# Graph attention over adjacency rows, twice, each with residual and normalisation

A Trainium2 kernel in raw Bass, and a series of changes to it. Each change is traced through the code, then its result is given.

The kernel works through the nodes in tiles of 128 rows. The tensor engine packs each adjacency row into codes in `ps_code`, the vector engine turns these into up to 40 neighbour columns, and pool gathers the key rows of the first 20 slots; entries beyond these are moved to other rows through the maps `to_spill` and `to_row`. In the first pass a `step` lists tile `t`, scores tile `t - 1` and finishes tile `t - 2` with the weighted sum in `ps_y`, the residual and the normalisation. Buffers with an index `b` alternate by tile, and each engine follows its own queue, ordered against the others only by semaphore counts and, within the vector engine, by `dve_chain`. A second pass repeats attention on the transformed rows, and when `flag` is set a dense path that redoes both passes runs in its place.

## The inputs

The reference program's inputs, by name, type and shape:

~~~text
x: float32 [8192, 128]
adj: int32 [8192, 8192]
L0_gnn_ks: float32 [8192, 128]
L1_gnn_W: float32 [128, 128]
L1_gnn_a: float32 [1, 4, 64]
~~~

## The kernel

This version passes the check below. Parts that the changes do not touch are left out, as marked.

~~~python
from contextlib import ExitStack
import concourse.bass as bass
from concourse import mybir
ALU = mybir.AluOpType
ACT = mybir.ActivationFunctionType
F32 = mybir.dt.float32
BF16 = mybir.dt.bfloat16
I32 = mybir.dt.int32
U32 = mybir.dt.uint32
AX = mybir.AxisListType.X
P = 128
PRIMARY = 20
SLOTS = 40
SPILL = SLOTS - PRIMARY
FOLD = 8
CHUNK = 64
MASKED = -9.0e15
LEAK = 0.2
EPS = 1e-5
def adj_resnorm_kernel(nc, x, adj, ks, W, a, out):
    N, D = x.shape
    H, HD = a.shape[1], a.shape[2] // 2
    TILES = N // P
    POS = N // FOLD
    NCH = POS // CHUNK
    ROW = D + H
    EXT = D + 2 * H
    wh_dram = nc.dram_tensor("wh_rows", (N, ROW), F32, kind="Internal").ap()
    x1_dram = nc.dram_tensor("x1_rows", (N, D), F32, kind="Internal").ap()
    dst_dram = nc.dram_tensor("dst_rows", (H, N), F32, kind="Internal").ap()
    GROUPS = N // 512
    x_v = x.rearrange("(t p) d -> p t d", p=P)
    with ExitStack() as ctx:
        def sb(name, shape, dt=F32):
            return ctx.enter_context(nc.sbuf_tensor(name, shape, dt))
        def bank(name):
            return ctx.enter_context(nc.psum_tensor(name, [P, 512], F32))
        def sem(name):
            return ctx.enter_context(nc.semaphore(name))
        adj_sb = sb("adj_sb", [P, 2, N], I32)
        hit = sb("hit", [P, 2, N], BF16)
        keys = sb("keys", [P, 2, PRIMARY + 1, ROW])
        weighed = sb("weighed", [P, PRIMARY + 1, D])
        prod = sb("prod", [P, 4, D])
        cand = sb("cand", [P, NCH * 8])
        codes = sb("codes", [P, SLOTS])
        code_int = sb("code_int", [P, SLOTS], I32)
        code_bits = sb("code_bits", [P, SLOTS], I32)
        code_pos_int = sb("code_pos_int", [P, SLOTS], I32)
        grid_bits = sb("grid_bits", [P, FOLD, SLOTS], I32)
        grid = sb("grid", [P, FOLD, SLOTS])
        cols = sb("cols", [P, 2, SLOTS])
        idx = sb("idx", [P, 2, PRIMARY + 1], U32)
        spill_end = sb("spill_end", [P, 2, 2])
        spill_n = sb("spill_n", [P, 1])
        spill_gt = sb("spill_gt", [P, SPILL])
# ... lines 57 to 130 left out
        S = {n: sem(n) for n in names}
# ... lines 132 to 135 left out
        T = {n: sem("second_" + n) for n in ("end_copied map_ready mapT_ready mapT_copied spread_ready back_ready e_ready "
# ... lines 137 to 148 left out
        def tiles_of(engine, step, first=4):
            with engine.Fori(0, (TILES - first) // 2) as q:
                for b in range(2):
                    step(q * 2 + (first + b), q + (first + b) // 2, b)
        def sparse(engine):
            engine.wait_ge(flag_ready, 1)
            return engine.value_load(flag[0:1, 0:1], min_val=0, max_val=1)
        def turns(engine, step):
            engine.sem_inc(settled, 1)
            with engine.Fori(0, GROUPS) as g:
                step(g)
        def dense_loads(sp):
            sp.dma_start(x_sb[:, :, :], ks.rearrange("(t p) d -> p t d", p=P)).then_inc(D0["values_in"], 16)
            with sp.Fori(0, TILES) as t:
                sp.wait_ge(D0["pass_done"], t + 1)
                sp.sem_inc(settled, 1)
                sp.dma_start(adj_row, adj[bass.ds(t * P, P), :]).then_inc(D0["adj_in"], 16)
                sp.dma_start(z[:, 0, :], x[bass.ds(t * P, P), :]).then_inc(D0["tile_in"], 16)
                sp.wait_ge(D0["wh_copied"], t + 2)
                sp.sem_inc(settled, 1)
                sp.dma_start(wh_dram[bass.ds(t * P, P), :], wh_sb[:, 0, 0:ROW]).then_inc(D0["stored"], 16)
                sp.dma_start(dst_dram[:, bass.ds(t * P, P)], dst_sb).then_inc(D0["stored"], 16)
                sp.dma_start(x1_dram[bass.ds(t * P, P), :], x1[:, 0, :]).then_inc(D0["stored"], 16)
                sp.wait_ge(D0["stored"], t * 48 + 48)
                sp.sem_inc(settled, 1)
            sp.wait_ge(D0["pass_done"], TILES + 1)
            sp.dma_start(x_sb[:, :, :], wh_dram[:, 0:D].rearrange("(t p) d -> p t d", p=P)).then_inc(D1["values_in"], 16)
            with sp.Fori(0, TILES) as t:
                for h in range(H):
                    sp.wait_ge(D1["pass_done"], t * H + h + 1)
                    sp.sem_inc(settled, 1)
                    if h == 0:
                        sp.dma_start(z[:, 0, :], x1_dram[bass.ds(t * P, P), :]).then_inc(D1["tile_in"], 16)
                    sp.dma_start(adj_row, adj[bass.ds(t * P, P), :]).then_inc(D1["adj_in"], 16)
                    sp.dma_start(key_row, dst_dram[h:h + 1, :].to_broadcast([P, N])).then_inc(D1["key_in"], 16)
                sp.wait_ge(D1["out_ready"], t + 2)
                sp.sem_inc(settled, 1)
                sp.dma_start(out[bass.ds(t * P, P), :], x1[:, 0, :]).then_inc(D1["stored"], 16)
                sp.wait_ge(D1["stored"], t * 16 + 16)
                sp.sem_inc(settled, 1)
            sp.wait_ge(D1["stored"], 16 * TILES)
        def dense_scalar(act):
            def turn(S, src, dst, m):
                act.wait_ge(S["turned"], m + 1)
                act.activation(blocks.rearrange("p a d -> p (a d)"), src, ACT.Copy).then_inc(S["block_ready"], 1)
                act.wait_ge(S["turned"], m + 2)
                act.activation(dst, ps_toT[:, :], ACT.Copy).then_inc(S["turned_copied"], 1)
            def exp_and_turn(S, n, base):
                act.wait_ge(S["neg_max_ready"], n + 2)
                act.activation(row, row, ACT.Exp, bias=neg_max[:, 0, :],
                               accum_out=rsum[:, 0, 0:1]).then_inc(S["prob_ready"], 1)
                act.wait_ge(S["prob_ready"], n + 2)
                def values_turn(g):
                    act.wait_ge(S["summed"], n * GROUPS + g + 1)
                    turn(S, row[:, bass.ds(g * 512, 512)], turned_sb.rearrange("p a d -> p (a d)"), n * GROUPS + g + base)
                turns(act, values_turn)
            def root(S, n):
                act.wait_ge(S["var_ready"], n + 2)
                act.activation(ln_var[:, :], mv[:, 0, 1:2], ACT.Ln, bias=eps_sb[:, :]).then_inc(act_chain, 1)
                act.wait_ge(act_chain, n + (TILES + 1 + (TILES if S is D1 else 0)))
                act.activation(rstd[:, 0, :], ln_var[:, :], ACT.Exp, scale=-0.5).then_inc(S["rstd_ready"], 1)
            act.wait_ge(D0["values_in"], 16)
            turns(act, lambda g: turn(D0, x_sb[:, bass.ds(g * 4, 4), :].rearrange("p a d -> p (a d)"),
                                      key_row[:, bass.ds(g * 512, 512)], g))
            with act.Fori(0, TILES) as t:
                act.wait_ge(D0["xT_ready"], t + 2)
                act.activation(x1T[:, :], ps_wh[:, 0:P], ACT.Copy).then_inc(D0["xT_copied"], 1)
                exp_and_turn(D0, t, GROUPS)
                root(D0, t)
                act.wait_ge(D0["x1T_ready"], t + 2)
                act.activation(x1T[:, :], ps_wh[:, 0:P], ACT.Copy).then_inc(D0["x1T_copied"], 1)
                act.wait_ge(D0["wh_ready"], t + 2)
                act.activation(src_all[:, bass.ds(t, 1), :].rearrange("p a h -> p (a h)"), ps_wh[:, ROW:EXT], ACT.Copy)
                act.activation(dst_sb, ps_xs[0:H, 0:P], ACT.Copy)
                act.activation(wh_sb[:, 0, 0:ROW], ps_wh[:, 0:ROW], ACT.Copy).then_inc(D0["wh_copied"], 1)
            with act.Fori(0, TILES) as t:
                for h in range(H):
                    exp_and_turn(D1, t * H + h, 0)
                act.wait_ge(D1["low_ready"], t + 2)
                act.activation(elu_exp[:, :], elu_low[:, :], ACT.Exp).then_inc(D1["exp_ready"], 1)
                root(D1, t)
        def dense_vector(dve, restart_chain, link, at):
            def softmax_and_sum(S, n):
                link(nc.vector.scalar_tensor_tensor(row, row, LEAK, row, ALU.mult, ALU.max))
                link(nc.vector.scalar_tensor_tensor(row, adj_row, 0.0, row, ALU.is_gt, ALU.mult))
                link(nc.vector.tensor_scalar(masked_row, adj_row, 0.0, MASKED, ALU.is_le, ALU.mult))
# ... lines 235 to 240 left out
                def add(g):
                    dve.wait_ge(S["summed"], n * GROUPS + g + 2)
                    nc.vector.tensor_tensor(acc, acc, ps_y[:, 0:D], ALU.add).then_inc(S["added"], 1)
                    dve.wait_ge(S["added"], n * GROUPS + g + 2)
                turns(dve, add)
            def norm(S, n, done):
                link(nc.vector.bn_stats(stats[:, :], z[:, 1, :]))
                nc.vector.bn_aggr(mv[:, 0, :], stats[:, :]).then_inc(S["var_ready"], 1)
                dve.wait_ge(S["rstd_ready"], n + 2)
                nc.vector.tensor_scalar(x1[:, 0, :], z[:, 1, :], mv[:, 0, 0:1], rstd[:, 0, :], ALU.subtract,
                                        ALU.mult).then_inc(done, 1)
            with dve.Fori(0, TILES) as t:
                restart_chain()
                def copy_scores(c):
                    dve.wait_ge(D0["scored"], t * GROUPS + c + 2)
                    nc.vector.tensor_copy(row[:, bass.ds(c * 512, 512)], ps_back[:, :]).then_inc(D0["score_copied"], 1)
                turns(dve, copy_scores)
                dve.wait_ge(D0["score_copied"], t * GROUPS + GROUPS + 1)
# ... lines 259 to 287 left out
        def dense_tensor(pe):
            mm = nc.tensor.matmul
            def turn(S, m):
                pe.wait_ge(S["block_ready"], m + 2)
                pe.wait_ge(S["turned_copied"], m + 1)
                for k in range(4):
                    last = nc.tensor.transpose(ps_toT[:, k * P:(k + 1) * P], blocks[:, k, :], ident[:, :])
                last.then_inc(S["turned"], 1)
            def sum_values(S, n, base):
                def group(g):
# ... lines 298 to 300 left out
                    for k in range(4):
                        last = mm(ps_y[:, 0:D], turned_sb[:, k, :],
                                  x_sb[:, bass.ds(g * 4 + k, 1), :].rearrange("p a d -> p (a d)"),
                                  start=(k == 0), stop=(k == 3))
                    last.then_inc(S["summed"], 1)
                turns(pe, group)
            turns(pe, lambda g: turn(D0, g))
# ... lines 308 to 313 left out
                def scores(c):
                    pe.wait_ge(D0["score_copied"], t * GROUPS + c + 1)
                    mm(ps_back[:, :], x1T[:, :], key_row[:, bass.ds(c * 512, 512)], start=True,
                       stop=True).then_inc(D0["scored"], 1)
# ... lines 318 to 321 left out
                pe.wait_ge(D0["x1T_copied"], t + 2)
                mm(ps_xs[0:H, 0:P], w_ext[:, D:ROW], x1T[:, :], start=True, stop=True)
                mm(ps_wh[:, 0:EXT], x1T[:, :], w_ext[:, :], start=True, stop=True).then_inc(D0["wh_ready"], 1)
            pe.wait_ge(D1["values_in"], 16)
            with pe.Fori(0, TILES) as t:
                for h in range(H):
                    sum_values(D1, t * H + h, 0)
        block = ctx.enter_context(nc.Block())
        @block.sync
        def _(sp):
            sp.dma_start(x_sb[:, :, :], x_v).then_inc(x_in, 16)
            sp.dma_start(w_ext[:, 0:D], W).then_inc(w_in, 16)
            sp.dma_start(a_sb, a.to_broadcast([P, H, 2 * HD])).then_inc(w_in, 16)
            def load_adj(t, b):
                sp.dma_start(adj_sb[:, b, :], adj[bass.ds(t * P, P), :]).then_inc(adj_in[b], 16)
            def store_wh(t, b):
                sp.wait_ge(wh_copied, t + 1)
                sp.dma_start(wh_dram[bass.ds(t * P, P), :], wh_sb[:, b, 0:ROW]).then_inc(stored[b], 16)
            load_adj(0, 0)
            load_adj(1, 1)
            def step(t, half, b):
                sp.wait_ge(hit_ready, t - 1)
                load_adj(t, b)
            step(2, 1, 0)
            step(3, 1, 1)
            def both(t, half, b):
                step(t, half, b)
                store_wh(t - 4, b)
            tiles_of(sp, both, 4)
            for t in range(TILES - 4, TILES):
                store_wh(t, t % 2)
            with sp.If(sparse(sp) == 0):
                def store_out(t, half, b):
                    sp.wait_ge(T["out_ready"], t + 1)
                    sp.dma_start(out[bass.ds(t * P, P), :], x1[:, b, :]).then_inc(out_stored[b], 16)
                tiles_of(sp, store_out, 0)
                for b in range(2):
                    sp.wait_ge(out_stored[b], 16 * (TILES // 2))
            with sp.Else():
                dense_loads(sp)
        @block.gpsimd
        def _(pool):
            nc.gpsimd.iota(pos_high[:, :], [[1, POS // 256]], base=0, channel_multiplier=0,
                           allow_small_or_imprecise_dtypes=True).then_inc(iotas, 1)
            nc.gpsimd.iota(pos_low[:, :], [[1, 256]], base=0, channel_multiplier=0,
                           allow_small_or_imprecise_dtypes=True).then_inc(iotas, 1)
            nc.gpsimd.iota(fold_base[:, :, :], [[POS, FOLD], [0, SLOTS]], base=1, channel_multiplier=0,
                           allow_small_or_imprecise_dtypes=True).then_inc(iotas, 1)
            nc.gpsimd.iota(pos_iota[:, :], [[1, P]], base=0, channel_multiplier=0,
                           allow_small_or_imprecise_dtypes=True).then_inc(iotas, 1)
            nc.gpsimd.iota(row_iota[:, :], [[0, 1]], base=0, channel_multiplier=1,
                           allow_small_or_imprecise_dtypes=True).then_inc(iotas, 1)
            def gather(t, half, b):
                pool.wait_ge(idx_ready, t + 1)
                if not isinstance(t, int) or t >= 2:
                    pool.wait_ge(weighted, t - 1)
                    pool.wait_ge(scored, t - 1)
                pool.sem_inc(settled, 1)
                for s in range(PRIMARY):
                    pool.indirect_dma_start(
                        out=keys[:, b, s, 0:D], out_offset=None, in_=ks,
                        in_offset=bass.IndirectOffsetOnAxis(ap=idx[:, b, s:s + 1], axis=0)).then_inc(gathered[b], 16)
                pool.wait_ge(spill_idx_ready, t + 1)
                pool.sem_inc(settled, 1)
                pool.indirect_dma_start(
                    out=keys[:, b, PRIMARY, 0:D], out_offset=None, in_=ks,
                    in_offset=bass.IndirectOffsetOnAxis(ap=idx[:, b, PRIMARY:PRIMARY + 1], axis=0)
                ).then_inc(spill_gathered[b], 16)
                nc.gpsimd.tensor_copy(idx_all[:, bass.ds(t, 1), :].rearrange("p a n -> p (a n)"), idx[:, b, :]).then_inc(idx_kept, 1)
            gather(0, 0, 0)
            gather(1, 0, 1)
            tiles_of(pool, gather, 2)
            with pool.If(sparse(pool) == 0):
                for b in range(2):
                    pool.wait_ge(stored[b], 16 * (TILES // 2))
                pool.wait_ge(idx_kept, TILES)
                pool.wait_ge(y_ready, TILES)
                def gather2(t, half, b):
                    nc.gpsimd.tensor_copy(idx[:, b, :], idx_all[:, bass.ds(t, 1), :].rearrange("p a n -> p (a n)")).then_inc(T["idx_copied"], 1)
                    pool.wait_ge(T["idx_copied"], t + 1)
                    if not isinstance(t, int) or t >= 2:
                        pool.wait_ge(T["y_ready"], t - 1)
                    pool.sem_inc(settled, 1)
                    for s in range(PRIMARY + 1):
                        pool.indirect_dma_start(
                            out=keys[:, b, s, :], out_offset=None, in_=wh_dram,
                            in_offset=bass.IndirectOffsetOnAxis(ap=idx[:, b, s:s + 1], axis=0)).then_inc(gathered2[b], 16)
                def gather2_free(t, half, b):
                    pool.wait_ge(gathered2[b], 336 * half)
                    gather2(t, half, b)
                gather2(0, 0, 0)
                gather2(1, 0, 1)
                tiles_of(pool, gather2_free, 2)
            with pool.Else():
                pool.wait_ge(flag_ready, 1)
        @block.scalar
        def _(act):
            act.preload_act_table_set("natural_log_exp_and_others")
            def hits(t, half, b):
                act.wait_ge(adj_in[b], half * 16 + 16)
                if not isinstance(t, int) or t >= 2:
                    act.wait_ge(packed, t - 1)
                act.activation(hit[:, b, :], adj_sb[:, b, :], ACT.Relu,
                               accum_out=edge_sum[:, bass.ds(t, 1)]).then_inc(hit_ready, 1)
            def root(t, half, b):
                act.wait_ge(var_ready, t + 1)
                act.activation(ln_var[:, :], mv[:, b, 1:2], ACT.Ln, bias=eps_sb[:, :]).then_inc(act_chain, 1)
                act.wait_ge(act_chain, t + 1)
                act.activation(rstd[:, b, :], ln_var[:, :], ACT.Exp, scale=-0.5).then_inc(rstd_ready, 1)
            def keep(t, half, b):
                act.wait_ge(x1_ready, t + 1)
                act.activation(x_sb[:, bass.ds(t, 1), :].rearrange("p a d -> p (a d)"), x1[:, b, :],
                               ACT.Copy).then_inc(x1_kept, 1)
                act.wait_ge(x1T_ready, t + 1)
                act.activation(x1T[:, :], ps_wh[:, 0:P], ACT.Copy).then_inc(x1T_copied, 1)
                act.wait_ge(wh_ready, t + 1)
                if not isinstance(t, int) or t >= 2:
                    act.wait_ge(stored[b], half * 16)
                act.activation(src_all[:, bass.ds(t, 1), :].rearrange("p a h -> p (a h)"), ps_wh[:, ROW:EXT], ACT.Copy)
                act.activation(wh_sb[:, b, 0:ROW], ps_wh[:, 0:ROW], ACT.Copy).then_inc(wh_copied, 1)
            def softmax(t, half, b):
                act.wait_ge(neg_max_ready, t + 1)
                act.activation(prob[:, b, 0, :], score[:, :], ACT.Exp, bias=neg_max[:, b, :],
                               accum_out=rsum[:, b, 0:1]).then_inc(prob_ready, 1)
            def copy_map(t, half, b):
                act.wait_ge(mapT_ready, t + 1)
                if not isinstance(t, int) or t >= 2:
                    act.wait_ge(y_ready, t - 1)
                act.activation(to_row[:, b, :], ps_toT[:, 0:P], ACT.Copy).then_inc(maps_done, 1)
            def weigh(t, half, b):
                if not isinstance(t, int) or t >= 1:
                    act.wait_ge(y_ready, t)
                act.wait_ge(prob_ready, t + 1)
                for s in range(PRIMARY):
                    act.activation(weighed[:, s, :], keys[:, b, s, 0:D], ACT.Copy, scale=prob[:, b, 0, s:s + 1])
                act.wait_ge(pf_done, t + 1)
                act.activation(weighed[:, PRIMARY, :], keys[:, b, PRIMARY, 0:D], ACT.Copy,
                               scale=prob_spill[:, b, 0:1]).then_inc(weighted, 1)
            def step(t, half, b, lists=True, attend=True, end=True):
                if end:
                    weigh(t - 2, half - 1, b)
                if lists and not (isinstance(t, int) and t == TILES - 1):
                    hits(t + 1, half + b, 1 - b)
                if lists:
                    copy_map(t, half, b)
                if end:
                    root(t - 2, half - 1, b)
                if attend:
                    softmax(t - 1, half - 1 + b, 1 - b)
                if end:
                    keep(t - 2, half - 1, b)
# ... lines 473 to 485 left out
            with act.If(sparse(act) == 0):
                def copy_ends(t, half, b):
                    act.activation(spill_end[:, b, :], end_all[:, bass.ds(t, 1), :].rearrange("p a n -> p (a n)"), ACT.Copy).then_inc(T["end_copied"], 1)
                def copy_map2(t, half, b):
                    act.wait_ge(T["mapT_ready"], t + 1)
                    act.activation(to_row[:, b, :], ps_toT[:, 0:P], ACT.Copy).then_inc(T["mapT_copied"], 1)
                def softmax2(t, half, b):
                    act.wait_ge(T["e_ready"], t + 1)
                    act.activation(prob[:, b, :, :], e[:, :, :], ACT.Exp).then_inc(T["prob_ready"], 1)
                def finish2(t, half, b):
# ... lines 496 to 500 left out
                    act.activation(rstd[:, b, :], ln_var[:, :], ACT.Exp, scale=-0.5).then_inc(T["rstd_ready"], 1)
                def step2(t, half, b, maps=True, attend=True, end=True):
                    if maps:
                        if not isinstance(t, int) or t >= 2:
# ... lines 505 to 521 left out
        def _(dve):
            count = [0]
            def restart_chain():
                dve.sem_clear(dve_chain)
                count[0] = 0
            def link(ins):
                count[0] += 1
                ins.then_inc(dve_chain, 1)
                dve.wait_ge(dve_chain, count[0])
            def at(buf, t):
                return buf[:, bass.ds(t, 1), :].rearrange("p a n -> p (a n)")
            def spread_over(ap, n, d):
                return ap.rearrange("p (a d) -> p a d", a=1).to_broadcast([P, n, d])
            def each(ap, n, d):
                return ap.rearrange("p (n a) -> p n a", a=1).to_broadcast([P, n, d])
# ... lines 537 to 544 left out
                nc.vector.memset(fold_bit[:, k, :], 2 ** k)
            nc.vector.tensor_scalar(scaled_id[:, FOLD, :], ident[:, :], 256.0, None, ALU.mult)
            nc.vector.tensor_scalar(scaled_id[:, FOLD + 1, :], ident[:, :], 1.0, None, ALU.mult).then_inc(consts, 1)
            dve.wait_ge(w_in, 32)
            for k, lo in ((0, HD), (1, 0)):
                link(nc.vector.tensor_tensor(wa, w_ext[:, 0:D].rearrange("p (h k) -> p h k", h=H),
                                             a_sb[:, :, lo:lo + HD], ALU.mult))
                link(nc.vector.tensor_reduce(w_ext[:, D + k * H:D + (k + 1) * H], wa, AX, ALU.add))
            nc.vector.memset(score_spill[:, :], 0.0).then_inc(w_ready, 1)
            dve.wait_ge(x_in, 16)
            def candidates(t, half, b):
                dve.wait_ge(packed, t + 1)
                dve.sem_inc(settled, 1)
                for c in range(NCH):
                    at_c = c * CHUNK % 512
                    last = nc.vector.max(cand[:, 8 * c:8 * c + 8], ps_code[c * CHUNK // 512][:, at_c:at_c + CHUNK])
                last.then_inc(cand_done, 1)
            def largest(dst, src):
                for r in range(0, SLOTS, 8):
                    link(nc.vector.max(dst[:, r:r + 8], src))
                    if r + 8 < SLOTS:
                        link(nc.vector.match_replace(src, dst[:, r:r + 8], src, 0.0))
            def lists(t, half, b):
                dve.wait_ge(cand_done, t + 1)
                dve.sem_inc(settled, 1)
                largest(codes[:, :], cand[:, :])
                link(nc.vector.tensor_copy(code_int[:, :], codes[:, :]))
                nc.vector.tensor_scalar(code_bits[:, :], code_int[:, :], POS.bit_length() - 1, None,
                                        ALU.logical_shift_right)
                link(nc.vector.tensor_scalar(code_pos_int[:, :], code_int[:, :], POS - 1, None, ALU.bitwise_and))
                nc.vector.tensor_tensor(grid[:, :, :], fold_base[:, :, :], spread_over(code_pos_int[:, :], FOLD, SLOTS),
                                        ALU.add)
                link(nc.vector.tensor_tensor(grid_bits[:, :, :], fold_bit[:, :, :],
                                             spread_over(code_bits[:, :], FOLD, SLOTS), ALU.bitwise_and))
                flat = grid[:, :, :].rearrange("p k s -> p (k s)")
                link(nc.vector.scalar_tensor_tensor(flat, grid_bits[:, :, :].rearrange("p k s -> p (k s)"), 0.0, flat,
                                                    ALU.is_gt, ALU.mult))
                largest(cols[:, b, :], flat)
                nc.vector.scalar_tensor_tensor(spill_gt[:, :], cols[:, b, PRIMARY:SLOTS], 0.0, ones[:, :], ALU.is_gt,
                                               ALU.mult, accum_out=spill_n[:, :]).then_inc(spill_n_ready, 1)
                if not isinstance(t, int) or t >= 2:
                    dve.wait_ge(idx_kept, t - 1)
                    dve.wait_ge(gathered[b], half * (16 * PRIMARY))
                    dve.wait_ge(spill_gathered[b], half * 16)
                nc.vector.tensor_scalar(idx[:, b, 0:PRIMARY], cols[:, b, 0:PRIMARY], -1.0, 0.0, ALU.add,
                                        ALU.max).then_inc(idx_ready, 1)
                link(nc.vector.tensor_scalar(at(neg_all, t), cols[:, b, :], 0.0, MASKED, ALU.is_le, ALU.mult))
            def spill_map(t, half, b):
                dve.wait_ge(end_ready, t + 1)
                link(nc.vector.tensor_copy(spill_end[:, b, :], ps_end[:, 0:2]))
                link(nc.vector.tensor_copy(at(end_all, t), spill_end[:, b, :]))
                make_map(b).then_inc(map_ready, 1)
            def make_map(b):
                link(nc.vector.tensor_scalar(below_end[:, :], pos_iota[:, :], spill_end[:, b, 1:2], None, ALU.is_lt))
                return nc.vector.scalar_tensor_tensor(to_spill[:, b, :], pos_iota[:, :], spill_end[:, b, 0:1],
                                                      below_end[:, :], ALU.is_ge, ALU.mult)
            def spill_idx(t, half, b):
                dve.wait_ge(mapT_ready, t + 1)
                link(nc.vector.scalar_tensor_tensor(slot_of[:, :], ps_pick[:, SPILL:SPILL + 1], -1.0,
                                                    row_iota[:, :], ALU.mult, ALU.add))
                link(nc.vector.tensor_scalar(at(slot_all, t), pos_iota[:, 0:SPILL], slot_of[:, 0:1], None, ALU.is_equal))
                link(nc.vector.scalar_tensor_tensor(picked[:, 0:SPILL], pos_iota[:, 0:SPILL], slot_of[:, 0:1],
                                                    ps_pick[:, 0:SPILL], ALU.is_equal, ALU.mult,
                                                    accum_out=col_spill[:, :]))
                nc.vector.tensor_scalar(idx[:, b, PRIMARY:PRIMARY + 1], col_spill[:, :], -1.0, 0.0, ALU.add,
                                        ALU.max).then_inc(spill_idx_ready, 1)
            def dots(t, half, b):
                dve.wait_ge(gathered[b], half * (16 * PRIMARY) + 16 * PRIMARY)
                for s in range(PRIMARY):
                    if s >= 4:
                        dve.wait_ge(dve_chain, count[0] - 3)
                    nc.vector.scalar_tensor_tensor(prod[:, s % 4, :], keys[:, b, s, 0:D], 1.0, at(x_sb, t), ALU.mult,
                                                   ALU.mult, accum_out=score[:, s:s + 1]).then_inc(dve_chain, 1)
                    count[0] += 1
                dve.wait_ge(dve_chain, count[0])
                dve.wait_ge(spill_gathered[b], half * 16 + 16)
                link(nc.vector.scalar_tensor_tensor(prod[:, 0, :], keys[:, b, PRIMARY, 0:D], 1.0,
                                                    ps_xs[:, b * D:(b + 1) * D],
                                                    ALU.mult, ALU.mult, accum_out=score_spill[:, :]))
                nc.vector.tensor_scalar(spread[:, 0:SPILL], at(slot_all, t), score_spill[:, 0:1], None,
                                        ALU.mult).then_inc(scored, 1)
            def maxima(t, half, b):
                dve.wait_ge(back_ready, t + 1)
                link(nc.vector.tensor_copy(score[:, PRIMARY:SLOTS], ps_back[:, 0:SPILL]))
                link(nc.vector.tensor_tensor(score[:, :], score[:, :], at(neg_all, t), ALU.add))
                link(nc.vector.scalar_tensor_tensor(score[:, :], score[:, :], LEAK, score[:, :], ALU.mult, ALU.max))
                link(nc.vector.tensor_reduce(rmax[:, 0:1], score[:, :], AX, ALU.max))
                nc.vector.tensor_scalar(neg_max[:, b, :], rmax[:, 0:1], -1.0, None, ALU.mult).then_inc(neg_max_ready, 1)
            def spill_prob(t, half, b):
                dve.wait_ge(pf_ready, t + 1)
                link(nc.vector.scalar_tensor_tensor(picked[:, 0:SPILL], at(slot_all, t), 1.0, ps_pf[:, 0:SPILL],
                                                    ALU.mult, ALU.mult, accum_out=prob_spill[:, b, 0:1]))
                nc.vector.reciprocal(rinv[:, b, 0:1], rsum[:, b, 0:1]).then_inc(pf_done, 1)
            def norm_stats(zb, b):
                link(nc.vector.bn_stats(stats[:, :], zb))
                return nc.vector.bn_aggr(mv[:, b, :], stats[:, :])
            def norm_a(t, half, b):
                dve.wait_ge(y_ready, t + 1)
                link(nc.vector.scalar_tensor_tensor(z[:, b, :], ps_y[:, 0:D], rinv[:, b, 0:1], at(x_sb, t),
                                                    ALU.mult, ALU.add))
                norm_stats(z[:, b, :], b).then_inc(var_ready, 1)
            def norm_b(t, half, b):
                dve.wait_ge(rstd_ready, t + 1)
                if not isinstance(t, int) or t >= 2:
                    dve.wait_ge(x1_kept, t - 1)
                nc.vector.tensor_scalar(x1[:, b, :], z[:, b, :], mv[:, b, 0:1], rstd[:, b, :], ALU.subtract,
                                        ALU.mult).then_inc(x1_ready, 1)
            def step(t, half, b, lst=True, attend=True, end=True):
                restart_chain()
                prev, last = (t - 1, half - 1 + b, 1 - b), (t - 2, half - 1, b)
                if lst:
                    candidates(t, half, b)
                if end:
                    spill_prob(*last)
                if lst:
                    lists(t, half, b)
                    spill_map(t, half, b)
                    spill_idx(t, half, b)
                if attend:
                    dots(*prev)
                if end:
                    norm_a(*last)
                if attend:
                    maxima(*prev)
                if end:
                    norm_b(*last)
                link(nc.vector.memset(score_spill[:, :], 0.0))
            step(0, 0, 0, attend=False, end=False)
            step(1, 0, 1, end=False)
            step(2, 1, 0)
            step(3, 1, 1)
            tiles_of(dve, step)
            step(TILES, TILES // 2, 0, lst=False)
            step(TILES + 1, TILES // 2, 1, lst=False, attend=False)
            restart_chain()
            link(nc.vector.tensor_scalar(bad[:, 0, :], neg_all[:, :, 0], -1.0, None, ALU.is_lt))
            link(nc.vector.tensor_scalar(bad[:, 1, :], end_all[:, :, 1], float(P), None, ALU.is_gt))
            link(nc.vector.tensor_scalar(masked_row[:, 0:TILES * SLOTS], neg_all[:, :, :].rearrange("p t s -> p (t s)"),
# ... lines 683 to 694 left out
            with dve.If(sparse(dve) == 0):
                def maps2(t, half, b):
                    dve.wait_ge(T["end_copied"], t + 1)
                    make_map(b).then_inc(T["map_ready"], 1)
                def scores2a(t, half, b):
                    dve.wait_ge(gathered2[b], half * 336 + 336)
                    nc.vector.tensor_tensor(
                        spread[:, :].rearrange("p (h s) -> p h s", h=H), spread_over(at(slot_all, t), H, SPILL),
                        each(keys[:, b, PRIMARY, D:ROW], H, SPILL), ALU.mult).then_inc(T["spread_ready"], 1)
                    link(nc.vector.tensor_tensor(e[:, :, 0:PRIMARY],
                                                 keys[:, b, 0:PRIMARY, D:ROW].rearrange("p s h -> p h s"),
                                                 each(at(src_all, t), H, PRIMARY), ALU.add))
# ... lines 707 to 735 left out
                def norm2_a(t, half, b):
                    dve.wait_ge(T["y_ready"], t + 1)
                    link(nc.vector.tensor_tensor(hn[:, :].rearrange("p (h k) -> p h k", h=H),
                                                 ps_y[:, 0:D].rearrange("p (h k) -> p h k", h=H),
                                                 each(rinv[:, b, :], H, HD), ALU.mult))
                    nc.vector.tensor_scalar(elu_low[:, :], hn[:, :], 0.0, None, ALU.min).then_inc(T["low_ready"], 1)
                def norm2_b(t, half, b):
# ... lines 743 to 749 left out
                    nc.vector.tensor_scalar(x1[:, b, :], z[:, b, :], mv[:, b, 0:1], rstd[:, b, :], ALU.subtract,
                                            ALU.mult).then_inc(T["out_ready"], 1)
                def step2(t, half, b, maps=True, attend=True, end=True):
                    restart_chain()
                    prev = (t - 1, half - 1 + b, 1 - b)
# ... lines 755 to 781 left out
        def _(pe):
            mm = nc.tensor.matmul
            def pack(t, half, b):
                pe.wait_ge(hit_ready, t + 1)
                if not isinstance(t, int) or t >= 1:
                    pe.wait_ge(cand_done, t)
                for c in range(2):
                    for k in range(FOLD):
                        lo = k * POS + c * 512
                        mm(ps_code[c][:, :], scaled_id[:, k, :], hit[:, b, lo:lo + 512], start=(k == 0), stop=False)
                    mm(ps_code[c][:, :], scaled_id[:, FOLD, :],
                       pos_high[:, 2 * c:2 * c + 2].rearrange("p (n a) -> p n a", a=1).to_broadcast([P, 2, 256]),
                       start=False, stop=False)
                    last = mm(ps_code[c][:, :], scaled_id[:, FOLD + 1, :],
                              pos_low[:, :].rearrange("p (a n) -> p a n", a=1).to_broadcast([P, 2, 256]),
                              start=False, stop=True)
                last.then_inc(packed, 1)
            def finish(t, half, b):
                pe.wait_ge(x1_ready, t + 1)
# ... lines 801 to 805 left out
            def back(t, half, b):
                pe.wait_ge(scored, t + 1)
                pe.wait_ge(maps_done, t + 1)
                mm(ps_back[:, 0:SPILL], to_row[:, b, :], spread[:, 0:SPILL], start=True, stop=True).then_inc(back_ready, 1)
            def ends(t, half, b):
                pe.wait_ge(spill_n_ready, t + 1)
                mm(ps_end[:, 0:1], upper[:, 0, :], spill_n[:, :], start=True, stop=True)
                mm(ps_end[:, 1:2], upper[:, 1, :], spill_n[:, :], start=True, stop=True).then_inc(end_ready, 1)
            def maps(t, half, b):
                pe.wait_ge(map_ready, t + 1)
                mm(ps_pick[:, 0:SPILL], to_spill[:, b, :], cols[:, b, PRIMARY:SLOTS], start=True, stop=True)
                mm(ps_pick[:, SPILL:SPILL + 1], to_spill[:, b, :], spill_end[:, b, 0:1], start=True, stop=True)
                if not isinstance(t, int) or t >= 1:
                    pe.wait_ge(maps_done, t)
                mm(ps_xs[:, b * D:(b + 1) * D], to_spill[:, b, :], x_sb[:, bass.ds(t, 1), :].rearrange("p a d -> p (a d)"),
                   start=True, stop=True)
                nc.tensor.transpose(ps_toT[:, 0:P], to_spill[:, b, :], ident[:, :]).then_inc(mapT_ready, 1)
            def probs(t, half, b):
                pe.wait_ge(prob_ready, t + 1)
                mm(ps_pf[:, 0:SPILL], to_spill[:, b, :], prob[:, b, 0, PRIMARY:SLOTS], start=True,
                   stop=True).then_inc(pf_ready, 1)
            def sum_rows(rows, b, done):
                for s in range(PRIMARY):
                    mm(ps_y[:, 0:D], ident[:, :], rows[:, s, 0:D], start=(s == 0), stop=False)
                mm(ps_y[:, 0:D], to_row[:, b, :], rows[:, PRIMARY, 0:D], start=False, stop=True).then_inc(done, 1)
            def weighted_sum(t, half, b):
                pe.wait_ge(weighted, t + 1)
                if not isinstance(t, int) or t >= 1:
                    pe.wait_ge(var_ready, t)
                sum_rows(weighed, b, y_ready)
            def step(t, half, b, lst=True, attend=True, end=True):
                prev, last = (t - 1, half - 1 + b, 1 - b), (t - 2, half - 1, b)
                if lst:
                    ends(t, half, b)
                    maps(t, half, b)
                if end:
                    weighted_sum(*last)
                if lst and not (isinstance(t, int) and t == TILES - 1):
                    pack(t + 1, half + b, 1 - b)
                if attend:
                    back(*prev)
                    probs(*prev)
                if end:
                    finish(*last)
            pe.wait_ge(consts, 1)
            pe.wait_ge(w_ready, 1)
            pe.wait_ge(x_in, 16)
            pack(0, 0, 0)
            step(0, 0, 0, attend=False, end=False)
            step(1, 0, 1, end=False)
# ... lines 856 to 866 left out
            with pe.If(sparse(pe) == 0):
                def maps2(t, half, b):
                    pe.wait_ge(T["map_ready"], t + 1)
                    if not isinstance(t, int) or t >= 1:
                        pe.wait_ge(T["mapT_copied"], t)
                    nc.tensor.transpose(ps_toT[:, 0:P], to_spill[:, b, :], ident[:, :]).then_inc(T["mapT_ready"], 1)
                def back2(t, half, b):
                    pe.wait_ge(T["spread_ready"], t + 1)
                    pe.wait_ge(T["mapT_copied"], t + 1)
                    mm(ps_back[:, 0:H * SPILL], to_row[:, b, :], spread[:, :], start=True, stop=True).then_inc(T["back_ready"], 1)
                def probs2(t, half, b):
                    pe.wait_ge(T["prob_ready"], t + 1)
                    mm(ps_pf[:, 0:H * SPILL], to_spill[:, b, :], prob[:, b, :, PRIMARY:SLOTS], start=True,
                       stop=True).then_inc(T["pf_ready"], 1)
                def step2(t, half, b, maps=True, attend=True, end=True):
                    prev = (t - 1, half - 1 + b, 1 - b)
                    if maps:
# ... lines 884 to 899 left out
_INS = ["x", "adj", "L0_gnn_ks", "L1_gnn_W", "L1_gnn_a"]
def kernel(**inputs):
# ... lines 902 to 906 left out
    for name in _INS:
        v = np.ascontiguousarray(inputs[name])
        arrays[f"in_{name}_dram"] = v
        args.append(nc.dram_tensor(f"in_{name}_dram", v.shape, mybir.dt.from_np(v.dtype), kind="ExternalInput").ap())
    out = nc.dram_tensor("out_dram", inputs["x"].shape, F32, kind="ExternalOutput").ap()
# ... lines 912 to 914 left out
~~~

## The check

Each version is built for the chip and then run in the instruction-level simulator with its race detector on. The run must end, and the outputs must be finite and agree with the reference within bounds. A version can fail by a data race (a PSUM bank conflict among them), a semaphore race, a deadlock, NaN or inf, wrong values, a read of memory that it has not written, or a refusal by the build. The simulator fills memory that was never written with NaN and refuses most reads of bytes that still belong to an earlier tile.

## Change 1, to the kernel above

~~~diff
--- before.py
+++ after.py
@@ -331,7 +331,7 @@
         def _(sp):
             sp.dma_start(x_sb[:, :, :], x_v).then_inc(x_in, 16)
             sp.dma_start(w_ext[:, 0:D], W).then_inc(w_in, 16)
-            sp.dma_start(a_sb, a.to_broadcast([P, H, 2 * HD])).then_inc(w_in, 16)
+            sp.dma_start(a_sb[:, :, :], a.to_broadcast([P, H, 2 * HD])).then_inc(w_in, 16)
             def load_adj(t, b):
                 sp.dma_start(adj_sb[:, b, :], adj[bass.ds(t * P, P), :]).then_inc(adj_in[b], 16)
             def store_wh(t, b):
@@ -445,8 +445,6 @@
                                accum_out=rsum[:, b, 0:1]).then_inc(prob_ready, 1)
             def copy_map(t, half, b):
                 act.wait_ge(mapT_ready, t + 1)
-                if not isinstance(t, int) or t >= 2:
-                    act.wait_ge(y_ready, t - 1)
                 act.activation(to_row[:, b, :], ps_toT[:, 0:P], ACT.Copy).then_inc(maps_done, 1)
             def weigh(t, half, b):
                 if not isinstance(t, int) or t >= 1:
@@ -566,7 +564,6 @@
                         link(nc.vector.match_replace(src, dst[:, r:r + 8], src, 0.0))
             def lists(t, half, b):
                 dve.wait_ge(cand_done, t + 1)
-                dve.sem_inc(settled, 1)
                 largest(codes[:, :], cand[:, :])
                 link(nc.vector.tensor_copy(code_int[:, :], codes[:, :]))
                 nc.vector.tensor_scalar(code_bits[:, :], code_int[:, :], POS.bit_length() - 1, None,
@@ -660,14 +657,14 @@
                     lists(t, half, b)
                     spill_map(t, half, b)
                     spill_idx(t, half, b)
+                if end:
+                    norm_a(*last)
                 if attend:
                     dots(*prev)
                 if end:
-                    norm_a(*last)
+                    norm_b(*last)
                 if attend:
                     maxima(*prev)
-                if end:
-                    norm_b(*last)
                 link(nc.vector.memset(score_spill[:, :], 0.0))
             step(0, 0, 0, attend=False, end=False)
             step(1, 0, 1, end=False)
@@ -837,9 +834,10 @@
                 prev, last = (t - 1, half - 1 + b, 1 - b), (t - 2, half - 1, b)
                 if lst:
                     ends(t, half, b)
-                    maps(t, half, b)
                 if end:
                     weighted_sum(*last)
+                if lst:
+                    maps(t, half, b)
                 if lst and not (isinstance(t, int) and t == TILES - 1):
                     pack(t + 1, half + b, 1 - b)
                 if attend:
~~~

This drops `copy_map`'s `y_ready` wait and the `settled` increment in `lists`, moves `norm_a` and `norm_b` earlier, puts `weighted_sum` before `maps`, and slices `a_sb` in full. Two things are to be checked: whether `weighted_sum` has read `to_row[:, b, :]` before `copy_map` rewrites it, and whether the waits in `norm_a` and `norm_b` can be met in the new order.

In tensor `step`, `weighted_sum(*last)` now precedes `maps(t, half, b)`. The last matmul of `weighted_sum` for tile `t - 2` reads `to_row[:, b, :]`; the transpose of `maps` for tile `t`, issued behind it, raises `mapT_ready` to `t + 1`. The Trainium skill's TensorE page states that matmuls start and complete in program order, and a transpose is one. `copy_map` waits for exactly that count before it writes `to_row[:, b, :]`, so the read is over.

`norm_a` for tile `t - 2` waits for `y_ready` at `t - 1`. `weighted_sum` needs `weighted` at `t - 1`, and `var_ready` at `t - 2` from the vector step before; `weigh` needs `pf_done` at `t - 1`, which `spill_prob(*last)` raises earlier in the vector step, and `ends` needs only `spill_n_ready` from `lists`. `norm_b` needs `rstd_ready` at `t - 1`; `root` runs before `softmax` in scalar's `step` and needs `var_ready` from `norm_a`. Its `x1_kept` count belongs to tile `t - 4`. Every count can be raised before its wait, and `cand_done` still holds `largest`.

Verdict: it passes the check.

Result: the version passed the check.

## Change 2, on top of change 1

~~~diff
--- before.py
+++ after.py
@@ -331,7 +331,7 @@
         def _(sp):
             sp.dma_start(x_sb[:, :, :], x_v).then_inc(x_in, 16)
             sp.dma_start(w_ext[:, 0:D], W).then_inc(w_in, 16)
-            sp.dma_start(a_sb[:, :, :], a.to_broadcast([P, H, 2 * HD])).then_inc(w_in, 16)
+            sp.dma_start(a_sb, a.to_broadcast([P, H, 2 * HD])).then_inc(w_in, 16)
             def load_adj(t, b):
                 sp.dma_start(adj_sb[:, b, :], adj[bass.ds(t * P, P), :]).then_inc(adj_in[b], 16)
             def store_wh(t, b):
@@ -662,9 +662,11 @@
                 if attend:
                     dots(*prev)
                 if end:
-                    norm_b(*last)
+                    norm_a(*last)
                 if attend:
                     maxima(*prev)
+                if end:
+                    norm_b(*last)
                 link(nc.vector.memset(score_spill[:, :], 0.0))
             step(0, 0, 0, attend=False, end=False)
             step(1, 0, 1, end=False)
~~~

This replaces `norm_b` after `dots` with another `norm_a(*last)`, moves `norm_b` behind `maxima`, and passes `a_sb` unsliced to its load. Two things are to be checked: whether `ps_y` still holds the tile's sum whenever `norm_a` reads it, and whether each count of `var_ready` gives `root` an `mv[:, b, :]` that nothing rewrites during its read.

`norm_a` reads `ps_y[:, 0:D]` inside a `link`, so each call's read is complete before the vector queue goes on. `weighted_sum` of tile 1 overwrites `ps_y` after `weighted` reaches 2; `weigh` raises that after `pf_done` reaches 2, and `spill_prob` raises this in vector `step(3, 1, 1)`. Both calls for tile 0 stand in `step(2, 1, 0)`, so both read the right sum, and later tiles are spaced by the same counts.

Each call also writes `mv[:, b, :]` through `bn_aggr` and adds one to `var_ready`. In `step(2, 1, 0)` the call ahead of `dots` raises it to 1, and `root` starts its `ACT.Ln` on `mv[:, 0, 1:2]`. `dots` waits for pool's gathers and `dve_chain`, the second call for `y_ready` at 1, already reached; none of these follows `root`. Its `bn_aggr` then rewrites `mv[:, 0, :]` while the read may be running. `rstd_ready` is awaited only in `norm_b`, behind `maxima`.

The second count for tile 0 also lets `root` of tile 1 through unearned, one step later.

Verdict: it fails with a data race.

Result: the version failed with a data race.

~~~text
RaceCondition: Single-core race (core 0)
WRITE(mv) without proper synchronization with prior op READ(mv) which is Activation instruction #30, but this WRITE is only synchronized with Activation instructions through #27.
Prior Instruction I-944 : ACT Activation wait:S[var_ready]>=1 out=[dt.float32@ln_var_set:[[1, 128], [1, 1]]] in=[dt.float32@mv_set+1:[[4, 128], [1, 1]], dt.float32@eps_sb_set:[[1, 128], [1, 1]], 1, 0] func=ActivationFunctionType.Ln  update:S[act_chain]++1
Current Instruction I-2082 : DVE BNStatsAggregate wait:S[dve_chain]>=55 out=[dt.float32@mv_set:[[4, 128], [1, 2]]] in=[dt.float32@stats_set:[[6, 128], [1, 6]]]  update:S[var_ready]++1
~~~

## Change 3, on top of change 1

This one passes the check and is taken as given; later changes start from it.

~~~diff
--- before.py
+++ after.py
@@ -331,7 +331,7 @@
         def _(sp):
             sp.dma_start(x_sb[:, :, :], x_v).then_inc(x_in, 16)
             sp.dma_start(w_ext[:, 0:D], W).then_inc(w_in, 16)
-            sp.dma_start(a_sb[:, :, :], a.to_broadcast([P, H, 2 * HD])).then_inc(w_in, 16)
+            sp.dma_start(a_sb, a.to_broadcast([P, H, 2 * HD])).then_inc(w_in, 16)
             def load_adj(t, b):
                 sp.dma_start(adj_sb[:, b, :], adj[bass.ds(t * P, P), :]).then_inc(adj_in[b], 16)
             def store_wh(t, b):
@@ -552,7 +552,6 @@
             dve.wait_ge(x_in, 16)
             def candidates(t, half, b):
                 dve.wait_ge(packed, t + 1)
-                dve.sem_inc(settled, 1)
                 for c in range(NCH):
                     at_c = c * CHUNK % 512
                     last = nc.vector.max(cand[:, 8 * c:8 * c + 8], ps_code[c * CHUNK // 512][:, at_c:at_c + CHUNK])
~~~

## Change 4, on top of change 3

~~~diff
--- before.py
+++ after.py
@@ -552,6 +552,7 @@
             dve.wait_ge(x_in, 16)
             def candidates(t, half, b):
                 dve.wait_ge(packed, t + 1)
+                dve.sem_inc(settled, 1)
                 for c in range(NCH):
                     at_c = c * CHUNK % 512
                     last = nc.vector.max(cand[:, 8 * c:8 * c + 8], ps_code[c * CHUNK // 512][:, at_c:at_c + CHUNK])
@@ -833,10 +834,9 @@
                 prev, last = (t - 1, half - 1 + b, 1 - b), (t - 2, half - 1, b)
                 if lst:
                     ends(t, half, b)
+                    maps(t, half, b)
                 if end:
                     weighted_sum(*last)
-                if lst:
-                    maps(t, half, b)
                 if lst and not (isinstance(t, int) and t == TILES - 1):
                     pack(t + 1, half + b, 1 - b)
                 if attend:
~~~

This restores the `settled` increment in `candidates` and puts `maps` back ahead of `weighted_sum` in the tensor engine's first-pass `step`. Two things are to be checked: whether `norm_a`, placed before `dots`, can always get its `y_ready` count, and whether `copy_map` writes `to_row[:, b, :]` only after the `weighted_sum` of two tiles earlier has read it.

`norm_a` of tile 0 runs in vector `step(2, 1, 0)` and waits for `y_ready` at 1. The tensor engine reaches `weighted_sum` of tile 0 behind `ends` and `maps` of tile 2. `ends` needs `spill_n_ready` at 3 from `lists`; `maps` needs `map_ready` at 3 from `spill_map` and `maps_done` at 2 from the earlier scalar step; `weighted` at 1 needs `pf_done` at 1 from `spill_prob(*last)`. The vector counts among these are raised ahead of `norm_a`, so the wait is met, and later steps keep this order.

The transpose in `maps` of tile 2 raises `mapT_ready` to 3 with `weighted_sum` of tile 0 still queued behind it. `copy_map` of tile 2 waits for that count alone, then writes `to_row[:, 0, :]`. The last matmul in `sum_rows` reads the same slot as tile 0's map. It waits for `weighted` at 1, from `weigh`, which stands ahead of `copy_map` in scalar's `step`. The write and the read are unordered, and tile 0's spill row can go through tile 2's map.

Verdict: it fails with a data race.

Result: the version failed with a data race.

~~~text
RaceCondition: Single-core race (core 0)
READ(to_row) without proper synchronization with prior op WRITE(to_row) which is Activation instruction #29, but this READ is only synchronized with Activation instructions through #27.
Prior Instruction I-942 : ACT Activation wait:S[mapT_ready]>=3 out=[dt.float32@to_row_set:[[256, 128], [1, 128]]] in=[dt.float32@ps_toT_set:[[512, 128], [1, 128]], 0, 1, 0] func=ActivationFunctionType.Copy  update:S[maps_done]++1
Current Instruction I-3644 :  PE Matmult out=[dt.float32@ps_y_set:[[512, 128], [1, 128]]] in=[dt.float32@weighed_set+2560:[[2688, 128], [1, 128]], dt.float32@to_row_set:[[256, 128], [1, 128]]] start_tensor_calc=False stop_tensor_calc=True tile_size=(128, 128) tile_position=(0, 0)  update:S[y_ready]++1
~~~
